# A change to a kernel

A Trainium2 kernel in raw Bass. Each change is traced through the code before it is run; then its result is given, and at the end why.

## The inputs

From the reference program:

~~~python
kernel_name = 'mk_prb_d2_jaxref_r8_5e99e5'
~~~

The reference program's inputs, by name, type and shape:

~~~text
L0_attn_x: float32 [8, 1024, 128]
L0_attn_g1: float32 [128]
L0_attn_b1: float32 [128]
L0_attn_Wqkv_a: float32 [128, 384]
L0_attn_bqkv_a: float32 [384]
L0_attn_Wp_a: float32 [128, 128]
L0_attn_bp_a: float32 [128]
L0_attn_Wqkv_s: float32 [128, 384]
L0_attn_bqkv_s: float32 [384]
L0_attn_Wo_s: float32 [128, 128]
L0_attn_bo_s: float32 [128]
L0_attn_Wo: float32 [128, 128]
L0_attn_bo: float32 [128]
L0_attn_gm: float32 [128]
L0_attn_bm: float32 [128]
L0_attn_W1: float32 [128, 512]
L0_attn_b1m: float32 [512]
L0_attn_W2: float32 [512, 128]
L0_attn_b2m: float32 [128]
L0_ffn_router_w: float32 [128, 8]
L0_ffn_router_b: float32 [8]
L0_ffn_w1: float32 [8, 128, 256]
L0_ffn_b1: float32 [8, 256]
L0_ffn_w2: float32 [8, 256, 128]
L0_ffn_b2: float32 [8, 128]
L1_attn_Wg_w: float32 [128, 128]
L1_attn_Wg_b: float32 [128]
L1_attn_Wr_w: float32 [128, 128]
L1_attn_Wr_b: float32 [128]
L1_attn_Wk_w: float32 [128, 128]
L1_attn_Wk_b: float32 [128]
L1_attn_Wv_w: float32 [128, 128]
L1_attn_Wv_b: float32 [128]
L1_attn_Wo_w: float32 [128, 128]
L1_attn_Wo_b: float32 [128]
L1_attn_mg: float32 [128]
L1_attn_mr: float32 [128]
L1_attn_mk: float32 [128]
L1_attn_mv: float32 [128]
L1_attn_w: float32 [16, 8]
L1_attn_u: float32 [16, 8]
L1_ffn_router_w: float32 [8, 128]
L1_ffn_w1: float32 [8, 128, 512]
L1_ffn_w2: float32 [8, 512, 128]
~~~

## The kernel

This version passes the check below. Parts that the changes do not touch are left out, as marked.

~~~python
from contextlib import ExitStack
import concourse.bass as bass
from concourse import mybir
ALU = mybir.AluOpType
ACT = mybir.ActivationFunctionType
F32 = mybir.dt.float32
BF16 = mybir.dt.bfloat16
U32 = mybir.dt.uint32
I32 = mybir.dt.int32
AX_X = mybir.AxisListType.X
P = 128
GT = 4
GC = GT * P
# ... lines 14 to 16 left out
ARENA = 18880
REG = 16384
def build(nc, I, out):
    B, L, D = I["L0_attn_x"].shape
    H = I["L1_attn_w"].shape[0]
    E = D // H
    TILES = B * L // P
    NG = TILES // GT
    EX = I["L0_ffn_w1"].shape[0]
    F0 = I["L0_ffn_w1"].shape[2]
    F1 = I["L1_ffn_w1"].shape[2]
    FM = I["L0_attn_W1"].shape[1]
    C0, C1, CM = F0 // P, F1 // P, FM // P
# ... lines 30 to 36 left out
    NT = 2 * TILES + EX
    XR = 8
    assert NT % XR == 0 and REG >= B * L + P * EX
    hT_d = nc.dram_tensor("hT_d", [NG, P, GC], F32, kind="Internal").ap()
    xs_d = [nc.dram_tensor(f"xs_d{i}", [EX * REG, D], F32, kind="Internal").ap() for i in range(2)]
# ... lines 42 to 44 left out
    with ExitStack() as ctx:
        def sb(name, shape, dt=F32):
            return ctx.enter_context(nc.sbuf_tensor(name, shape, dt))
        def sem(name):
            return ctx.enter_context(nc.semaphore(name))
        X = sb("X", [P, TILES, D])
# ... lines 51 to 54 left out
        cum = [sb(f"cum{i}", [P, (1 + i) * GT + 1, EX]) for i in range(2)]
        prod = sb("prod", [P, 2, 2 * GT, EX])
        dtmp = sb("dtmp", [P, 2, 2 * GT])
        ones = sb("ones", [P, P])
        ebase = sb("ebase", [P, EX])
# ... lines 60 to 84 left out
        fb1 = sb("fb1", [P, EX, C0])
# ... lines 86 to 97 left out
        big = [sb(f"big{i}", [P, H * GC // 2]) for i in range(4)]
# ... lines 99 to 119 left out
        used = [0]
        def carve(*shape, dt=F32):
            n = 1
            for d in shape:
                n *= d
            w = n if dt == F32 else (n + 1) // 2
            a = arena[:, used[0]:used[0] + w]
            used[0] += w
            assert used[0] <= ARENA, used[0]
            if dt != F32:
                a = a.bitcast(dt)
            if len(shape) == 2:
                a = a.rearrange("p (a b) -> p a b", a=shape[0])
            if len(shape) == 3:
                a = a.rearrange("p (a b c) -> p a b c", a=shape[0], b=shape[1])
            return a
# ... lines 136 to 144 left out
        used[0] = 0
# ... lines 146 to 171 left out
        used[0] = 0
        xT = carve(L + 4)
        DF = carve(2, GC)
        MX = [big[2][:, i * 4 * GC:(i + 1) * 4 * GC].rearrange("p (c t) -> p c t", c=4) for i in range(2)]
        YN = [[big[3][:, (2 * i + q) * GC:(2 * i + q + 1) * GC].rearrange("p (j f) -> p j f", j=GT) for q in range(2)] for i in range(2)]
# ... lines 177 to 181 left out
        RW = carve(GC)
        SQ = carve(GC)
# ... lines 184 to 210 stand in the diff
        assert used[0] <= ARENA, used
        ring = [ctx.enter_context(nc.psum_tensor(f"ring{i}", [P, 2, GC], F32)) for i in range(2)]
# ... lines 213 to 215 left out
        psY = ctx.enter_context(nc.psum_tensor("psY", [P, GC], F32))
        SETUP = 5
        N_CONSTS = 43
        START = 64
        counters = []
        def counter(name):
            counters.append(sem(name))
            return counters[-1]
        class S:
            dturn = counter("dturn")
            dfree = counter("dfree")
            aturn = counter("aturn")
            afree = counter("afree")
# ... lines 229 to 234 left out
            hn = counter("hn")
# ... lines 236 to 266 left out
            ols = counter("ols")
# ... lines 268 to 301 left out
            facc = counter("facc")
            fact = counter("fact")
            fdown = counter("fdown")
            fup = counter("fup")
            rank = [counter("rank0"), counter("rank1")]
            dread = counter("dread")
            cum = [counter("cum0"), counter("cum1")]
            dest = [counter("dest0"), counter("dest1")]
# ... lines 310 to 315 stand in the diff
            tbl = counter("tbl")
            tab = counter("tab")
            ytab = counter("ytab")
            gath = [sem(f"gath{i}") for i in range(4)]
            comb = counter("comb")
            xs = [counter(f"xs{i}") for i in range(8)]
            ys = [counter("ys0"), counter("ys1")]
            xtp = counter("xtp")
            xt = counter("xt")
            wu = counter("wu")
            wd = counter("wd")
            mup = counter("mup")
            mact = counter("mact")
            mdn = counter("mdn")
            my = counter("my")
            hT_out = [counter("hT_out0"), counter("hT_out1")]
            sent = [counter("sent0"), counter("sent1")]
            fx = [counter("fx0"), counter("fx1")]
# ... lines 334 to 346 left out
            waits_alone = sem("waits_alone")
            ffnw = [sem("ffnw0"), sem("ffnw1")]
        def h_e(ap):
            return ap.rearrange("p (h e) -> p h e", e=E)
        N2 = NG // 2
# ... lines 352 to 358 left out
        def first(t):
# ... lines 360 to 372 left out
        dturn, aturn = {}, {}
        for g in PERIODS:
            for j in range(GT):
                for q in range(8):
# ... lines 377 to 383 left out
                    if 0 <= t - 1 < TILES and q in (4, 6):
                        dturn["lo"[q // 2 - 2], t - 1] = len(dturn)
                    if preps(g):
                        if at == (0, 7) or at == (1, 1):
                            aturn["p", n, j] = len(aturn)
                        if at >= (1, 3) and at <= (1, 6):
                            aturn["p", n, q - 1] = len(aturn)
                        if at == (1, 2) or at >= (1, 7) and at <= (2, 2):
                            dturn["p", n, 8 * j + q - 10] = len(dturn)
                        if at == (3, 0):
# ... lines 394 to 399 stand in the diff
        W1 = big[3][:, EX * DW:EX * DW + FM].rearrange("p (c f) -> p c f", c=CM)
# ... lines 401 to 429 stand in the diff
                for c in range(2):
                    m = T.matmul(ring[i][:, c, :], W1[:, 2 * i + c, :], fx[par], start=True, stop=True)
                m.then_inc(S.fup, 1)
            def down(g, par):
                pe.wait_ge(S.fact, 4 * g + 4 + START)
                pe.wait_ge(S.facc, g - 1 + START)
                for j in range(GT):
                    for c in range(CM):
                        T.matmul(psO[par][:, j, :], HS[par][:, c, j * P:(j + 1) * P], W2[:, c, :], start=(c == 0), stop=False)
                    m = T.matmul(psO[par][:, j, :], ones_row[:, :], b2m_row[:, :], start=False, stop=True)
                m.then_inc(S.fdown, 1)
# ... lines 441 to 452 left out
            down(NG - 1, 1)
        def mlp_act(act):
            V = nc.scalar
            with act.Fori(0, N2) as b:
                for par in range(2):
                    g = 2 * b + par
                    act.wait_ge(S.fdown, g - 1 + START)
                    for i in range(2):
                        act.wait_ge(S.fup, 2 * g + i + 1 + START)
# ... lines 462 to 476 stand in the diff
            base = (tiles + 1) * n + START
            c = cum[layer]
            if layer == 0 and n > 0:
                pool.wait_ge(S.dturn, dturn["r", n - 1] + 1 + START)
            if layer == 1:
                pool.wait_ge(S.rank[1], n + START)
            pool.sem_inc(S.waits_alone, 1)
            V.tensor_copy(c[:, 0, :], c[:, tiles, :]).then_inc(S.cum[layer], 1)
            pool.wait_ge(S.rt1 if layer else S.rt0, osum_at)
            pool.sem_inc(S.waits_alone, 1)
# ... lines 487 to 496 left out
        def destinations(dve, layer, n, o, read):
            V = nc.vector
            tiles = (1 + layer) * GT
            base = 4 * n + START
# ... lines 501 to 505 left out
        def destinations_end(dve, layer, n):
            V = nc.vector
            tiles = (1 + layer) * GT
            base = 4 * n + START
# ... lines 510 to 517 left out
        def scatter(pool, layer, n, slot, src):
# ... lines 519 to 521 left out
            for k in range(2):
                for j in range(tiles):
                    nc.gpsimd.indirect_dma_start(out=xs_d[layer][:, :],
                                                 out_offset=bass.IndirectOffsetOnAxis(ap=didx[layer][slot][:, k, j:j + 1], axis=0),
                                                 in_=src(j), in_offset=None).then_inc(S.scat[layer][slot], 16)
        def clear_ends(pool, layer):
            pool.wait_ge(S.zero, 2 * layer + 2 + START)
            pool.sem_inc(S.waits_alone, 1)
            for e in range(EX):
                nc.gpsimd.indirect_dma_start(out=xs_d[layer][:, :], out_offset=bass.IndirectOffsetOnAxis(ap=zidx[:, e:e + 1], axis=0),
                                             in_=prod[:, :, :, :].rearrange("p a b c -> p (a b c)"), in_offset=None).then_inc(S.zeros, 16)
        def totals(pe, layer, bank):
            T = nc.tensor
            n = (NG, B)[layer]
# ... lines 536 to 587 stand in the diff
                sp.wait_ge(S.scat[layer][q], 16 * TILES)
# ... lines 589 to 609 stand in the diff
        def moe_pool(pool, layer):
            V = nc.gpsimd
            first = NT * layer
# ... lines 613 to 630 stand in the diff
            early(0, 0, 0)
            early(1, 1, 0)
            middle(0, 0)
# ... lines 634 to 647 stand in the diff
            first = NT * layer
            chunks = CH[layer]
            def turn(i, s, k):
                pe.wait_ge(S.xs[s], 16 * (NT // XR * layer + k + 1) + START)
                pe.wait_ge(S.xt, first + i - 1 + START)
                T.transpose(ring[1][:, s % 2, 0:P], XB[:, s, :], ident[:, :]).then_inc(S.xtp, 1)
            def up(i, s):
                pe.wait_ge(S.xt, first + i + 1 + START)
# ... lines 656 to 689 stand in the diff
            def features(i, s, k):
                dve.wait_ge(S.xtp, first + i + 1 + START)
                dve.wait_ge(S.mup, first + i - 1 + START)
                V.tensor_copy(XTm[s % 2], ring[1][:, s % 2, 0:P]).then_inc(S.xt, 1)
            def result(i, s, k):
                dve.wait_ge(S.mdn, first + i + 1 + START)
# ... lines 696 to 702 stand in the diff
                pass
            moe_steps(dve, features, nothing, result)
        def gather(pool, layer, n, dst, slot, released):
            pool.wait_ge(S.comb, released)
            pool.sem_inc(S.waits_alone, 1)
            for k in range(2):
# ... lines 709 to 715 stand in the diff
            dve.wait_ge(S.gath[slot], 128 * count)
            for k in range(2):
                if k == 1:
                    dve.wait_ge(S.comb, 8 * (NG * layer + n) + 4 + START)
                for j in range(GT):
                    t = GT * n + j
                    V.scalar_tensor_tensor(out=X[:, t, :], in0=src[:, k, j, :], scalar=wk[layer][:, t, k:k + 1], in1=X[:, t, :],
                                           op0=ALU.mult, op1=ALU.add).then_inc(S.comb, 1)
        def tail_sp(sp):
            for n in range(NG):
                sp.wait_ge(S.comb, 8 * (NG + n + 1) + START)
                sp.sem_inc(S.waits_alone, 1)
                sp.dma_start(out_d[n], X[:, n * GT:(n + 1) * GT, :]).then_inc(S.out, 16)
            sp.wait_ge(S.out, 16 * NG)
        def tail_pool(pool):
            for q in range(2):
                pool.wait_ge(S.ys[q], 16 * (NT // 2) + START)
                pool.sem_inc(S.waits_alone, 1)
            pool.wait_ge(S.ytab, 2 + START)
            pool.sem_inc(S.waits_alone, 1)
            for n in range(NG):
# ... lines 737 to 743 stand in the diff
        def mixer_order(prologue, batch):
# ... lines 745 to 750 stand in the diff
                pool.wait_ge(S.lnc, 12 * n + 8 + START)
                pool.sem_inc(S.waits_alone, 1)
                V.tensor_scalar(rstd, mv[:, :, 1], EPS, 1.0, ALU.add, ALU.mult).then_inc(S.lnc_rstd, 1)
                pool.wait_ge(S.lnc_rstd, 2 * n + 1 + START)
                pool.sem_inc(S.waits_alone, 1)
                V.tensor_tensor(rstd, rstd, half[:, :], ALU.pow).then_inc(S.lnc_rstd, 1)
            def differences(b):
                pool.wait_ge(S.xT, 2 * b + 2 + START)
                pool.sem_inc(S.waits_alone, 1)
                pool.wait_ge(S.xT0, b + 1 + START)
                pool.sem_inc(S.waits_alone, 1)
                for q in range(2):
                    V.tensor_tensor(DF[:, q, :], xT[:, 1 + q * GC:1 + (q + 1) * GC], xT[:, q * GC:(q + 1) * GC], ALU.subtract)\
                        .then_inc(S.diff, 1)
            def gate(n, q):
                pool.wait_ge(S.cs, n + 1 + START)
                pool.sem_inc(S.waits_alone, 1)
                pool.wait_ge(S.rs, n + 2 - q + START)
                pool.sem_inc(S.waits_alone, 1)
# ... lines 770 to 802 stand in the diff
        def mixer_act(act):
            V = nc.scalar
            def features(n, q):
# ... lines 806 to 808 left out
                if q == 1:
                    act.wait_ge(S.xT, n + 1 + START)
                    V.activation(xT[:, 0:1], xT[:, L:L + 1], ACT.Copy).then_inc(S.xT0, 1)
# ... lines 812 to 844 left out
                V.activation(RS, RS, ACT.Exp, scale=-0.5).then_inc(S.rs, 2)
            mixer_order(prologue, batch)
# ... lines 847 to 853 stand in the diff
                    V.bn_stats(st6[:, j, :], X[:, bass.ds(n * GT + j, 1), :].rearrange("p a d -> p (a d)")).then_inc(S.lnc, 1)
                dve.wait_ge(S.lnc, 12 * n + 4 + START)
                dve.sem_inc(S.waits_alone, 1)
# ... lines 857 to 896 left out
            def add(n):
                dve.wait_ge(S.mo, n + 1 + START)
                xg = X[:, bass.ds(n * GT, GT), :]
# ... lines 900 to 906 left out
            def batch(b, follows, more):
# ... lines 908 to 928 left out
                destinations(dve, 1, b, psY[:, 160:160 + 2 * GT * EX], S.dread)
                dve.wait_ge(S.dread, b + 1 + START)
                destinations_end(dve, 1, b)
                centred(n + 1, 1)
# ... lines 933 to 939 stand in the diff
            T = nc.tensor
            def features(n, q):
# ... lines 942 to 984 left out
            def batch(b, follows, more):
# ... lines 986 to 998 left out
                rank_of(pe, 1, b, psY[:, 160:160 + 2 * GT * EX]).then_inc(S.rank[1], 1)
                centre(n + 1)
                if more:
                    router(n + 2, 0, b + 1)
# ... lines 1003 to 1048 stand in the diff
            pass
        def state_of(t):
# ... lines 1051 to 1055 left out
        def _(sp):
            def load(dst, src, scattered=False):
                sp.dma_start(dst, src, allow_slow_non_contiguous=scattered).then_inc(S.loaded, 16)
                n_load[0] += 16
# ... lines 1060 to 1092 left out
            def stack(n, pair):
                s, par = n % 3, n % 2
# ... lines 1095 to 1103 left out
                row = 0
# ... lines 1105 to 1121 left out
            def hidden_store(n):
                sp.wait_ge(S.hT, n + 1 + START)
                sp.dma_start(hT_d[n], hT).then_inc(S.hT_out[n % 2], 16)
            def first_weights():
                sp.wait_ge(S.aturn, aturn["s", TILES - GT, 7] + 1 + START)
                sp.dma_start(w_up[0][:, :, 0:F0], I["L0_ffn_w1"].rearrange("e d f -> d e f")).then_inc(S.ffnw[0], 16)
                for c in range(C0):
                    sp.dma_start(w_dn[0][:, :, c * D:(c + 1) * D], I["L0_ffn_w2"][:, c * P:(c + 1) * P, :].rearrange("e f d -> f e d"))\
                        .then_inc(S.ffnw[0], 16)
                sp.dma_start(w_dn[0][:, :, F0:F0 + D], I["L0_ffn_b2"].partition_broadcast(P)).then_inc(S.ffnw[0], 16)
                sp.dma_start(W1, I["L0_attn_W1"].rearrange("d (c f) -> d c f", c=CM)).then_inc(S.ffnw[0], 16)
                sp.dma_start(W2, I["L0_attn_W2"].rearrange("(c f) d -> f c d", c=CM)).then_inc(S.ffnw[0], 16)
            def residuals(a, b):
                sp.wait_ge(S.xres_out, 16 * b + START)
                for n in range(a, b):
                    sp.dma_start(X[:, n * GT:(n + 1) * GT, :], xr_d[n]).then_inc(S.xload, 16)
            tokens(0)
            for g in PERIODS:
                if g > 0:
                    residual_load(g - 1)
                if g + 3 < NG:
# ... lines 1143 to 1148 stand in the diff
                    stack(g + 2, 0)
                if g == NG - 1:
                    residuals(0, NG - 2)
# ... lines 1152 to 1160 left out
        def _(pool):
            V = nc.gpsimd
            done = 0
# ... lines 1164 to 1211 left out
            def norm(n):
                base = 6 * n + START
# ... lines 1214 to 1284 left out
            def dispatch(n, i):
# ... lines 1286 to 1290 left out
                nc.gpsimd.indirect_dma_start(out=xs_d[0][:, :], out_offset=bass.IndirectOffsetOnAxis(ap=didx[0][n % 2][:, k, j:j + 1], axis=0),
                                             in_=XN[n % 4][:, j, :], in_offset=None).then_inc(S.scat[0][n % 2], 16)
            def select(t, q):
                w = PB[q % 4]
                pool.wait_ge(S.afree, aturn["s", t, q] + 1 + START)
                if first(t):
                    own = w.rearrange("p a b c -> p (a b c)")[:, 0:2 * P].rearrange("p (a c) -> p a c", a=2)
                else:
                    own = w[:, :, 1, :]
                    V.affine_select(out=w[:, :, 0, :], in_=w[:, :, 0, :], compare_op=ALU.is_gt, fill=0.0, base=0, pattern=[[0, 2], [-1, P]],
# ... lines 1301 to 1306 stand in the diff
                    t = GT * g + j
                    for q in range(8):
                        at = j, q
                        if attends(g) and q % 2 == 0 and q > 0:
# ... lines 1311 to 1316 stand in the diff
                            if at == (0, 3):
                                norm(n)
# ... lines 1319 to 1358 left out
        def _(act):
# ... lines 1360 to 1377 left out
            def bank(*key):
                act.wait_ge(S.aturn, aturn[key] + 1 + START)
                return ring[1][:, aturn[key] % 2, :]
# ... lines 1381 to 1552 left out
        def _(dve):
# ... lines 1554 to 1580 left out
            def bank(*key):
                dve.wait_ge(S.dturn, dturn[key] + 1 + START)
                return ring[0][:, dturn[key] % 2, :]
# ... lines 1584 to 1684 left out
            for g in PERIODS:
                n = g + 2
                for j in range(GT):
                    t = GT * g + j
                    for q in range(8):
# ... lines 1690 to 1710 left out
                        if preps(g):
# ... lines 1712 to 1740 left out
                                route_weights(dve, S.rt0, n, 0)
                            if at == (3, 0):
# ... lines 1743 to 1748 stand in the diff
            T = nc.tensor
            pe.wait_ge(S.loaded, n_load[0])
            pe.wait_ge(S.consts, N_CONSTS)
            for i in range(8):
                m = T.transpose(ring[i // 4][:, 0, :].rearrange("p (a b) -> p a b", a=GT)[:, i % 4, :], wsq[:, i, :], ident[:, :])
            m.then_inc(S.wT, 1)
            T.transpose(psY[:, 0:EX], rw1r[:, :], ident[0:EX, 0:EX])
# ... lines 1756 to 1770 left out
            def dbank(*key):
                pe.wait_ge(S.dfree, dturn[key] - 1 + START)
                return ring[0][:, dturn[key] % 2, :]
# ... lines 1774 to 1931 left out
            for g in PERIODS:
                n = g + 2
                for j in range(GT):
                    t = GT * g + j
                    for q in range(8):
# ... lines 1937 to 1968 left out
                        if preps(g):
# ... lines 1970 to 1979 left out
                            if at == (3, 0):
# ... lines 1981 to 1986 stand in the diff
    import numpy as _np
# ... lines 1988 to 1991 left out
    arrays, I = {}, {}
    for name in inputs:
        a = _np.ascontiguousarray(inputs[name])
        arrays[f"in_{name}_dram"] = a
        I[name] = nc.dram_tensor(f"in_{name}_dram", a.shape, _mybir.dt.from_np(a.dtype), kind="ExternalInput").ap()
# ... lines 1997 to 2001 left out
~~~

## The check

Each version is built for the chip and then run in the instruction-level simulator with its race detector on. The run must end, and the outputs must be finite and agree with the reference within bounds. A version can fail by a data race, a semaphore race, a deadlock, NaN or inf, wrong values, a read of memory that it has not written, or a refusal by the build. The simulator fills memory that was never written with NaN and refuses most reads of bytes that still belong to an earlier tile.

## Change 1, to the kernel above

~~~diff
--- before.py
+++ after.py
@@ -184,27 +184,25 @@
         CS = carve(2, GC)
         RS = carve(2, GC)
         OT = carve(2, GC)
-        GB = [carve(2, GT, P) for _ in range(2)]
+        GB = [big[2][:, i * 2 * GC:(i + 1) * 2 * GC].rearrange("p (k j f) -> p k j f", k=2, j=GT) for i in range(4)]
         GL = [big[3][:, i * 2 * GC:(i + 1) * 2 * GC].rearrange("p (k j f) -> p k j f", k=2, j=GT) for i in range(4)]
         XB = DF.rearrange("p q (a t) -> p (q a) t", t=P)
         XTm = [carve(P) for _ in range(2)]
         HM = [carve(GC) for _ in range(2)]
-        WBU = [carve(GC) for _ in range(2)]
-        WBD = [carve(GC) for _ in range(2)]
+        WBU = [carve(GC) for _ in range(4)]
+        WBD = [carve(GC) for _ in range(4)]
         YB = [carve(2, P) for _ in range(2)]
-        i128 = carve(NT)
-        eidf = carve(NT)
-        xoff = carve(NT)
-        ttmp = carve(NT)
-        tab = carve(2 * NT).bitcast(I32).rearrange("p (a n) -> p a n", a=2)
-        ti = carve(EX).bitcast(I32)
-        szf = carve(EX)
-        last = carve(1)
-        gap = carve(EX)
-        cend = carve(EX)
-        yacc = carve(2, TILES)
-        ytmp = carve(2, TILES)
-        ytab = [carve(2 * TILES).bitcast(U32).rearrange("p (k t) -> p k t", k=2) for _ in range(2)]
+        def tables_at(place):
+            used[0] = place
+            a = {k: carve(NT) for k in ("i128", "eidf", "xoff", "ttmp")}
+            a["tab"] = carve(2 * NT).bitcast(I32).rearrange("p (a n) -> p a n", a=2)
+            a["ti"] = carve(EX).bitcast(I32)
+            a.update({k: carve(EX) for k in ("szf", "gap", "cend")})
+            a["last"] = carve(1)
+            a.update({k: carve(2, TILES) for k in ("yacc", "ytmp")})
+            a["ytab"] = carve(2 * TILES).bitcast(U32).rearrange("p (k t) -> p k t", k=2)
+            return a
+        TB = [tables_at(L + 4 + 12 * GC), tables_at(used[0])]
         used[0] = L + 4 + 2 * GC
         fx = [carve(GC) for _ in range(2)]
         HS = [carve(4, GC) for _ in range(2)]
@@ -310,6 +308,8 @@
             scat = [[sem("scat00"), sem("scat01")], [sem("scat10"), sem("scat11")]]
             scattered = counter("scattered")
             total = counter("total")
+            tsize = counter("tsize")
+            fbias = sem("fbias")
             tabi = counter("tabi")
             zero = counter("zero")
             zeros = sem("zeros")
@@ -394,6 +394,8 @@
                             dturn["r", n] = len(dturn)
                     if maxes(g) and at == (3, 5):
                         aturn["m", g + 1] = len(aturn)
+                    if g == NG - 1 and at == (2, 0):
+                        dturn["z", 0] = len(dturn)
         UW, DW = F0 + C0, F0 + D
         w_up = [big[2][:, 0:EX * UW].rearrange("p (e f) -> p e f", e=EX), big[0][:, :].rearrange("p (e f) -> p e f", e=EX)]
         w_dn = [big[3][:, 0:EX * DW].rearrange("p (e f) -> p e f", e=EX), big[1][:, :].rearrange("p (e f) -> p e f", e=EX)]
@@ -401,29 +403,30 @@
         W2 = big[3][:, EX * DW + FM:EX * DW + 2 * FM].rearrange("p (c d) -> p c d", c=CM)
         psO = [psA, psL]
         CH = [C0, C1]
-        def mlp_sp(sp):
+        def mlp_load(sp, g, par):
+            sp.wait_ge(S.fup, 2 * (g - 1) + START)
+            sp.sem_inc(S.waits_alone, 1)
+            sp.dma_start(fx[par], hT_d[g]).then_inc(S.fx[par], 16)
+        def mlp_first(sp):
             for q in range(2):
                 sp.wait_ge(S.hT_out[q], 16 * N2 + START)
                 sp.sem_inc(S.waits_alone, 1)
                 sp.wait_ge(S.scat[0][q], 16 * TILES)
                 sp.sem_inc(S.waits_alone, 1)
-            def load(g, par):
-                sp.wait_ge(S.fup, 2 * (g - 1) + START)
-                sp.sem_inc(S.waits_alone, 1)
-                sp.dma_start(fx[par], hT_d[g]).then_inc(S.fx[par], 16)
-            load(0, 0)
-            load(1, 1)
+            mlp_load(sp, 0, 0)
+            mlp_load(sp, 1, 1)
+        def mlp_sp(sp):
             sp.dma_start(w_up[1], I["L1_ffn_w1"].rearrange("e d f -> d e f")).then_inc(S.ffnw[1], 16)
             sp.dma_start(w_dn[1].rearrange("p e (c d) -> p e c d", c=C1), I["L1_ffn_w2"].rearrange("e (c f) d -> f e c d", c=C1))\
                 .then_inc(S.ffnw[1], 16)
             with sp.Fori(1, N2) as b:
-                load(2 * b, 0)
-                load(2 * b + 1, 1)
+                mlp_load(sp, 2 * b, 0)
+                mlp_load(sp, 2 * b + 1, 1)
         def mlp_pe(pe):
             T = nc.tensor
-            pe.wait_ge(S.dfree, len(dturn) + START)
-            pe.wait_ge(S.afree, len(aturn) + START)
-            pe.wait_ge(S.ols, TILES + START)
+            pe.wait_ge(S.mact, 2 * NT + START)
+            pe.wait_ge(S.xt, NT + START)
+            pe.wait_ge(S.my, NT + START)
             pe.wait_ge(S.ffnw[0], 96)
             def up(g, par, i):
                 pe.wait_ge(S.fact, 2 * (2 * g + i - 1) + START)
@@ -462,15 +465,18 @@
                         for c in range(2):
                             V.activation(HS[par][:, 2 * i + c, :], ring[i][:, c, :], ACT.Gelu, bias=b1m[:, 2 * i + c:2 * i + c + 1])\
                                 .then_inc(S.fact, 1)
+        MERGED = 3 * NG // 4
         def mlp_dve(dve):
             V = nc.vector
             dve.wait_ge(S.xload, 16 * NG + START)
-            with dve.Fori(0, N2) as b:
-                for par in range(2):
-                    g = 2 * b + par
-                    dve.wait_ge(S.fdown, g + 1 + START)
-                    xg = X[:, bass.ds(g * GT, GT), :]
-                    V.tensor_tensor(xg, psO[par][:, :, :], xg, ALU.add).then_inc(S.facc, 1)
+            for g in range(NG):
+                dve.wait_ge(S.fdown, g + 1 + START)
+                xg = X[:, g * GT:(g + 1) * GT, :]
+                V.tensor_tensor(xg, psO[g % 2][:, :, :], xg, ALU.add).then_inc(S.facc, 1)
+                for n in range(MERGED * g // NG, MERGED * (g + 1) // NG):
+                    dve.wait_ge(S.facc, n + 1 + START)
+                    combine(dve, 0, n, GB[n % 4], n % 4, n // 4 + 1)
+            dve.wait_ge(S.facc, NG + START)
         def cumulate(pool, layer, n, osum_at):
             V = nc.gpsimd
             tiles = (1 + layer) * GT
@@ -536,52 +542,67 @@
             tiles = (1 + layer) * GT
             pe.wait_ge(S.cum[layer], (tiles + 1) * n + START)
             pe.wait_ge(S.dest[layer], 4 * n + START)
-            T.matmul(bank[:, 0:EX], ones[:, :], cum[layer][:, tiles, :], start=True, stop=True).then_inc(S.total, 1)
-        TBL = 45
-        def tables(dve, layer, bank):
+            return T.matmul(bank[:, 0:EX], ones[:, :], cum[layer][:, tiles, :], start=True, stop=True)
+        TBL = 44
+        def tables_start(dve, layer, bank, read):
             V = nc.vector
-            at = [START + layer * TBL]
-            def step(m, sem=None):
-                m.then_inc(S.tbl, 1)
-                at[0] += 1
-            def done():
-                dve.wait_ge(S.tbl, at[0])
-            dve.wait_ge(S.total, layer + 1 + START)
+            a, at = TB[layer], START + layer * TBL
             V.memset(prod[:, :, :, :], 0.0).then_inc(S.zero, 1)
             V.tensor_scalar(zidx[:, :], bank[:, 0:EX], pcol[:, 0:1], None, ALU.add).then_inc(S.zero, 1)
-            step(V.tensor_scalar(last, bank[:, EX - 1:EX], 1.0, None, ALU.add))
-            step(V.scalar_tensor_tensor(out=ti, in0=bank[:, 0:EX], scalar=float(P - 1), in1=ebase[:, :], op0=ALU.add, op1=ALU.subtract))
-            done()
-            step(V.tensor_scalar(ti, ti, 7, 7, ALU.logical_shift_right, ALU.logical_shift_left))
-            done()
-            step(V.tensor_copy(szf, ti))
-            done()
-            step(V.tensor_tensor_scan(cend, ones[:, 0:EX], szf, 0.0, ALU.mult, ALU.add))
-            step(V.tensor_scalar(gap, szf, -1.0, float(REG), ALU.mult, ALU.add))
-            step(V.memset(eidf, 0.0))
-            step(V.tensor_copy(xoff, i128))
-            done()
-            for e in range(EX - 1):
-                step(V.tensor_scalar(ttmp, i128, cend[:, e:e + 1], gap[:, e:e + 1], ALU.is_ge, ALU.mult))
-                step(V.scalar_tensor_tensor(out=eidf, in0=i128, scalar=cend[:, e:e + 1], in1=eidf, op0=ALU.is_ge, op1=ALU.add))
-                done()
-                step(V.tensor_tensor(xoff, xoff, ttmp, ALU.add))
-                done()
-            step(V.tensor_scalar(tab[:, 0, :], xoff, last, None, ALU.min))
-            V.tensor_copy(tab[:, 1, :], eidf).then_inc(S.tab, 1)
-            done()
-            step(V.tensor_copy(yacc, dt[layer][:, :, :]))
-            done()
-            for e in range(1, EX):
-                step(V.scalar_tensor_tensor(out=ytmp, in0=dt[layer][:, :, :], scalar=float(e * REG),
-                                            in1=gap[:, e - 1:e].unsqueeze(2).to_broadcast([P, 2, TILES]), op0=ALU.is_ge, op1=ALU.mult))
-                done()
-                step(V.tensor_tensor(yacc, yacc, ytmp, ALU.subtract))
-                done()
-            V.tensor_copy(ytab[layer][:, :, :], yacc).then_inc(S.ytab, 1)
-            assert at[0] == START + (layer + 1) * TBL, at
-        def moe_sp(sp, layer):
-            first = NT * layer
+            V.tensor_scalar(a["last"], bank[:, EX - 1:EX], 1.0, None, ALU.add).then_inc(S.tbl, 1)
+            V.scalar_tensor_tensor(out=a["ti"], in0=bank[:, 0:EX], scalar=float(P - 1), in1=ebase[:, :], op0=ALU.add, op1=ALU.subtract)\
+                .then_inc(read, 1)
+            V.tensor_copy(a["xoff"], a["i128"]).then_inc(S.tbl, 1)
+            V.memset(a["eidf"], 0.0).then_inc(S.tbl, 1)
+        def tables_sizes(dve, layer):
+            V = nc.vector
+            a, at = TB[layer], START + layer * TBL + 3
+            V.tensor_scalar(a["ti"], a["ti"], 7, 7, ALU.logical_shift_right, ALU.logical_shift_left).then_inc(S.tbl, 1)
+            dve.wait_ge(S.tbl, at + 1)
+            V.tensor_copy(a["szf"], a["ti"]).then_inc(S.tbl, 1)
+            dve.wait_ge(S.tbl, at + 2)
+            V.tensor_tensor_scan(a["cend"], ones[:, 0:EX], a["szf"], 0.0, ALU.mult, ALU.add).then_inc(S.tbl, 1)
+            V.tensor_scalar(a["gap"], a["szf"], -1.0, float(REG), ALU.mult, ALU.add).then_inc(S.tbl, 1)
+        def tables_expert(dve, layer, e):
+            V = nc.vector
+            a, at = TB[layer], START + layer * TBL + 7 + 3 * e
+            dve.wait_ge(S.tbl, at)
+            V.tensor_scalar(a["ttmp"], a["i128"], a["cend"][:, e:e + 1], a["gap"][:, e:e + 1], ALU.is_ge, ALU.mult).then_inc(S.tbl, 1)
+            V.scalar_tensor_tensor(out=a["eidf"], in0=a["i128"], scalar=a["cend"][:, e:e + 1], in1=a["eidf"], op0=ALU.is_ge, op1=ALU.add)\
+                .then_inc(S.tbl, 1)
+            dve.wait_ge(S.tbl, at + 1)
+            V.tensor_tensor(a["xoff"], a["xoff"], a["ttmp"], ALU.add).then_inc(S.tbl, 1)
+        def tables_end(dve, layer):
+            V = nc.vector
+            a, at = TB[layer], START + layer * TBL + 28
+            dve.wait_ge(S.tbl, at)
+            V.tensor_scalar(a["tab"][:, 0, :], a["xoff"], a["last"], None, ALU.min).then_inc(S.tbl, 1)
+            V.tensor_copy(a["tab"][:, 1, :], a["eidf"]).then_inc(S.tab, 1)
+            V.tensor_copy(a["yacc"], dt[layer][:, :, :]).then_inc(S.tbl, 1)
+        def tables_rows(dve, layer, e):
+            V = nc.vector
+            a, at = TB[layer], START + layer * TBL + 30 + 2 * (e - 1)
+            dve.wait_ge(S.tbl, at)
+            V.scalar_tensor_tensor(out=a["ytmp"], in0=dt[layer][:, :, :], scalar=float(e * REG),
+                                   in1=a["gap"][:, e - 1:e].unsqueeze(2).to_broadcast([P, 2, TILES]), op0=ALU.is_ge, op1=ALU.mult)\
+                .then_inc(S.tbl, 1)
+            dve.wait_ge(S.tbl, at + 1)
+            V.tensor_tensor(a["yacc"], a["yacc"], a["ytmp"], ALU.subtract).then_inc(S.tbl, 1)
+            if e == EX - 1:
+                dve.wait_ge(S.tbl, at + 2)
+                V.tensor_copy(a["ytab"], a["yacc"]).then_inc(S.ytab, 1)
+        def row_numbers(pool, layer):
+            V = nc.gpsimd
+            a = TB[layer]
+            V.iota(a["ttmp"].bitcast(I32), pattern=[[P, NT]], base=0, channel_multiplier=0).then_inc(S.tabi, 1)
+            pool.wait_ge(S.tabi, 2 * layer + 1 + START)
+            V.tensor_copy(a["i128"], a["ttmp"].bitcast(I32)).then_inc(S.tabi, 1)
+        def moe_load(sp, layer, i, s):
+            sp.wait_ge(S.xtp, NT * layer + i - XR + 1 + START)
+            sp.sem_inc(S.waits_alone, 1)
+            row = sp.value_load(TB[layer]["tab"][0:1, 0, bass.ds(i, 1)], min_val=0, max_val=EX * REG - P)
+            sp.dma_start(XB[:, s, :], xs_d[layer][bass.ds(row, P), :]).then_inc(S.xs[s], 16)
+        def moe_first(sp, layer):
             sp.wait_ge(S.tab, layer + 1 + START)
             sp.sem_inc(S.waits_alone, 1)
             for q in range(2):
@@ -589,21 +610,18 @@
                 sp.sem_inc(S.waits_alone, 1)
             sp.wait_ge(S.zeros, 16 * EX * (layer + 1))
             sp.sem_inc(S.waits_alone, 1)
-            def load(i, s):
-                sp.wait_ge(S.xtp, first + i - XR + 1 + START)
-                sp.sem_inc(S.waits_alone, 1)
-                row = sp.value_load(tab[0:1, 0, bass.ds(i, 1)], min_val=0, max_val=EX * REG - P)
-                sp.dma_start(XB[:, s, :], xs_d[layer][bass.ds(row, P), :]).then_inc(S.xs[s], 16)
+            for s in range(XR):
+                moe_load(sp, layer, s, s)
+        def moe_sp(sp, layer):
+            first = NT * layer
             def store(i, s):
                 sp.wait_ge(S.my, first + i + 2 + START)
                 sp.sem_inc(S.waits_alone, 1)
                 sp.dma_start(ys_d[layer].rearrange("(t p) d -> p t d", p=P)[:, bass.ds(i, 2), :], YB[s]).then_inc(S.ys[s], 16)
-            for s in range(XR):
-                load(s, s)
             with sp.Fori(0, NT // XR - 1) as k:
                 for s in range(0, XR, 2):
-                    load(XR * k + XR + s, s)
-                    load(XR * k + XR + s + 1, s + 1)
+                    moe_load(sp, layer, XR * k + XR + s, s)
+                    moe_load(sp, layer, XR * k + XR + s + 1, s + 1)
                     store(XR * k + s, s // 2 % 2)
             for s in range(0, XR, 2):
                 store(NT - XR + s, s // 2 % 2)
@@ -613,18 +631,18 @@
             uw, dw = (UW, F1)[layer], (DW, F1)[layer]
             pool.wait_ge(S.tab, layer + 1 + START)
             pool.sem_inc(S.waits_alone, 1)
-            with pool.Fori(0, NT // 2) as k:
-                for s in range(2):
-                    i = 2 * k + s
-                    e = pool.value_load(tab[0:1, 1, bass.ds(i, 1)], min_val=0, max_val=EX - 1)
-                    pool.wait_ge(S.mup, first + i - 1 + START)
+            with pool.Fori(0, NT // 4) as k:
+                for s in range(4):
+                    i = 4 * k + s
+                    e = pool.value_load(TB[layer]["tab"][0:1, 1, bass.ds(i, 1)], min_val=0, max_val=EX - 1)
+                    pool.wait_ge(S.mup, first + i - 3 + START)
                     pool.sem_inc(S.waits_alone, 1)
-                    pool.wait_ge(S.mact, 2 * (first + i - 1) + START)
+                    pool.wait_ge(S.mact, 2 * (first + i - 3) + START)
                     pool.sem_inc(S.waits_alone, 1)
                     V.tensor_copy(WBU[s][:, 0:uw], w_up[layer][:, bass.ds(e, 1), :].rearrange("p a f -> p (a f)")).then_inc(S.wu, 1)
-                    pool.wait_ge(S.mdn, first + i - 1 + START)
+                    pool.wait_ge(S.mdn, first + i - 3 + START)
                     pool.sem_inc(S.waits_alone, 1)
-                    pool.wait_ge(S.my, first + i - 1 + START)
+                    pool.wait_ge(S.my, first + i - 3 + START)
                     pool.sem_inc(S.waits_alone, 1)
                     V.tensor_copy(WBD[s][:, 0:dw], w_dn[layer][:, bass.ds(e, 1), :].rearrange("p a f -> p (a f)")).then_inc(S.wd, 1)
         def moe_steps(eng, early, middle, late):
@@ -634,14 +652,14 @@
             with eng.Fori(0, NT // XR - 1) as k:
                 for s in range(XR):
                     early(XR * k + s + 2, (s + 2) % XR, k + (s + 2) // XR)
-                    middle(XR * k + s + 1, (s + 1) % 2)
+                    middle(XR * k + s + 1, (s + 1) % 4)
                     late(XR * k + s, s, k)
             k = NT // XR - 1
             for s in range(XR):
                 if s + 2 < XR:
                     early(XR * k + s + 2, s + 2, k)
                 if s + 1 < XR:
-                    middle(XR * k + s + 1, (s + 1) % 2)
+                    middle(XR * k + s + 1, (s + 1) % 4)
                 late(XR * k + s, s, k)
         def moe_pe(pe, layer):
             T = nc.tensor
@@ -656,34 +674,35 @@
                 pe.wait_ge(S.wu, first + i + 1 + START)
                 pe.wait_ge(S.mact, 2 * (first + i - 1) + START)
                 for c in range(chunks):
-                    m = T.matmul(ring[0][:, s, c * P:(c + 1) * P], WBU[s][:, c * P:(c + 1) * P], XTm[s], start=True, stop=True)
+                    m = T.matmul(ring[0][:, s % 2, c * P:(c + 1) * P], WBU[s][:, c * P:(c + 1) * P], XTm[s % 2], start=True, stop=True)
                 m.then_inc(S.mup, 1)
             def down(i, s, k):
                 pe.wait_ge(S.mact, 2 * (first + i + 1) + START)
                 pe.wait_ge(S.wd, first + i + 1 + START)
                 pe.wait_ge(S.my, first + i - 1 + START)
                 for c in range(chunks):
-                    m = T.matmul(psO[s % 2][:, 0, :], HM[s % 2][:, c * P:(c + 1) * P], WBD[s % 2][:, c * P:(c + 1) * P],
+                    m = T.matmul(psO[s % 2][:, 0, :], HM[s % 2][:, c * P:(c + 1) * P], WBD[s % 4][:, c * P:(c + 1) * P],
                                  start=(c == 0), stop=(c == chunks - 1))
                 m.then_inc(S.mdn, 1)
             if layer == 0:
-                pe.wait_ge(S.fact, 4 * NG + START)
-                pe.wait_ge(S.facc, NG + START)
+                pe.wait_ge(S.dfree, len(dturn) + START)
+                pe.wait_ge(S.afree, len(aturn) + START)
+                pe.wait_ge(S.ols, TILES + START)
             moe_steps(pe, turn, up, down)
         def moe_act(act, layer):
             V = nc.scalar
             first = NT * layer
-            with act.Fori(0, NT // 2) as k:
-                for s in range(2):
-                    i = 2 * k + s
+            with act.Fori(0, NT // 4) as k:
+                for s in range(4):
+                    i = 4 * k + s
                     act.wait_ge(S.mup, first + i + 1 + START)
                     act.wait_ge(S.mdn, first + i - 1 + START)
                     if layer == 0:
                         for c in range(C0):
-                            V.activation(HM[s][:, c * P:(c + 1) * P], ring[0][:, s, c * P:(c + 1) * P], ACT.Relu,
+                            V.activation(HM[s % 2][:, c * P:(c + 1) * P], ring[0][:, s % 2, c * P:(c + 1) * P], ACT.Relu,
                                          bias=WBU[s][:, F0 + c:F0 + c + 1]).then_inc(S.mact, 1)
                     else:
-                        V.activation(HM[s], ring[0][:, s, :], ACT.Gelu).then_inc(S.mact, 2)
+                        V.activation(HM[s % 2], ring[0][:, s % 2, :], ACT.Gelu).then_inc(S.mact, 2)
         def moe_dve(dve, layer):
             V = nc.vector
             first = NT * layer
@@ -696,7 +715,7 @@
                 dve.wait_ge(S.ys[s // 2 % 2], 16 * (NT // 4 * layer + 2 * k + s // 4) + START)
                 y = YB[s // 2 % 2][:, s % 2, :]
                 if layer == 0:
-                    V.tensor_tensor(y, psO[s % 2][:, 0, :], WBD[s % 2][:, F0:F0 + D], ALU.add).then_inc(S.my, 1)
+                    V.tensor_tensor(y, psO[s % 2][:, 0, :], WBD[s % 4][:, F0:F0 + D], ALU.add).then_inc(S.my, 1)
                 else:
                     V.tensor_copy(y, psO[s % 2][:, 0, :]).then_inc(S.my, 1)
             def nothing(i, s):
@@ -709,7 +728,7 @@
                 for j in range(GT):
                     t = GT * n + j
                     nc.gpsimd.indirect_dma_start(out=dst[:, k, j, :], out_offset=None, in_=ys_d[layer][:, :],
-                                                 in_offset=bass.IndirectOffsetOnAxis(ap=ytab[layer][:, k, t:t + 1], axis=0))\
+                                                 in_offset=bass.IndirectOffsetOnAxis(ap=TB[layer]["ytab"][:, k, t:t + 1], axis=0))\
                         .then_inc(S.gath[slot], 16)
         def combine(dve, layer, n, src, slot, count):
             V = nc.vector
@@ -737,7 +756,7 @@
                 gather(pool, 1, n, GL[n % 4], n % 4, 8 * (NG + n - 3) + START)
         def tail_dve(dve):
             for n in range(NG):
-                combine(dve, 1, n, GL[n % 4], n % 4, (8 if n % 4 < 2 else 0) + n // 4 + 1)
+                combine(dve, 1, n, GL[n % 4], n % 4, NG // 4 + n // 4 + 1)
         psAf = psA[:, :, :].rearrange("p a b -> p (a b)")
         psLf = psL[:, :, :].rearrange("p a b -> p (a b)")
         psTf = psT[:, :, :].rearrange("p a b -> p (a b)")
@@ -745,6 +764,16 @@
             prologue()
             for b in range(B):
                 batch(b, b > 0, b < B - 1)
+        def fetch(pool, n):
+            gather(pool, 0, n, GB[n % 4], n % 4, 8 * (n - 3) + START)
+        def gather_pool(pool):
+            for q in range(2):
+                pool.wait_ge(S.ys[q], 16 * (NT // 4) + START)
+                pool.sem_inc(S.waits_alone, 1)
+            pool.wait_ge(S.ytab, 1 + START)
+            pool.sem_inc(S.waits_alone, 1)
+            for n in range(MERGED):
+                fetch(pool, n)
         def mixer_pool(pool):
             V = nc.gpsimd
             def rstd_of(n):
@@ -770,33 +799,22 @@
                 pool.wait_ge(S.mo, n - 1 + START)
                 pool.sem_inc(S.waits_alone, 1)
                 V.tensor_tensor(OT[:, q, :], CS[:, q, :], RS[:, q, :], ALU.mult).then_inc(S.ot, 1)
-            def fetch(n):
-                gather(pool, 0, n, GB[n % 2], n % 2, 8 * (n - 1) + START)
             def prologue():
-                for q in range(2):
-                    pool.wait_ge(S.ys[q], 16 * (NT // 4) + START)
-                    pool.sem_inc(S.waits_alone, 1)
-                pool.wait_ge(S.ytab, 1 + START)
-                pool.sem_inc(S.waits_alone, 1)
-                for n in range(2):
-                    fetch(n)
                 for n in range(2):
                     rstd_of(n)
-                    fetch(n + 2)
                 differences(0)
+                row_numbers(pool, 1)
             def batch(b, follows, more):
                 n = 2 * b
                 if more:
                     rstd_of(n + 2)
-                    if n + 4 < NG:
-                        fetch(n + 4)
                 cumulate(pool, 1, b, 29 * b + 25 + START)
                 if more:
                     rstd_of(n + 3)
                     differences(b + 1)
                 gate(n, 0)
-                if n + 5 < NG:
-                    fetch(n + 5)
+                for m in range(MERGED + n, min(MERGED + n + 2, NG)):
+                    fetch(pool, m)
                 scatter(pool, 1, b, b % 2, lambda j: YN[b % 2][j // GT][:, j % GT, :])
                 gate(n + 1, 1)
             mixer_order(prologue, batch)
@@ -847,7 +865,8 @@
         def mixer_dve(dve):
             V = nc.vector
             def merge(n):
-                combine(dve, 0, n, GB[n % 2], n % 2, n // 2 + 1)
+                if n >= MERGED:
+                    combine(dve, 0, n, GB[n % 4], n % 4, n // 4 + 1)
             def norm_stats(n):
                 dve.wait_ge(S.comb, 8 * n + 8 + START)
                 for j in range(GT):
@@ -933,7 +952,16 @@
                 if more:
                     mix(n + 2, 0)
             mixer_order(prologue, batch)
-            tables(dve, 1, psY)
+            dve.wait_ge(S.total, 1 + START)
+            dve.wait_ge(S.tabi, 4 + START)
+            tables_start(dve, 1, psY, S.tsize)
+            dve.wait_ge(S.tsize, 1 + START)
+            tables_sizes(dve, 1)
+            for e in range(EX - 1):
+                tables_expert(dve, 1, e)
+            tables_end(dve, 1)
+            for e in range(1, EX):
+                tables_rows(dve, 1, e)
             add(2 * B - 2)
             add(2 * B - 1)
         def mixer_pe(pe):
@@ -1003,46 +1031,38 @@
                     router(n + 3, 1, b + 1)
                 variance(n + 1)
             mixer_order(prologue, batch)
-            totals(pe, 1, psY)
+            totals(pe, 1, psY).then_inc(S.total, 1)
             output(2 * B - 2, 0, False)
             output(2 * B - 1, 1, False)
         def sp_rest(sp):
+            mlp_first(sp)
+            moe_sp(sp, 0)
             mlp_sp(sp)
-            moe_sp(sp, 0)
+            moe_first(sp, 1)
             moe_sp(sp, 1)
             tail_sp(sp)
         def pool_rest(pool):
-            V = nc.gpsimd
-            pool.wait_ge(S.ffnw[0], 64)
-            V.tensor_copy(w_up[0][:, :, F0:F0 + C0], fb1[:, :, :]).then_inc(S.tabi, 1)
-            pool.wait_ge(S.hn, 4 * NG + START)
-            V.iota(ttmp.bitcast(I32), pattern=[[P, NT]], base=0, channel_multiplier=0).then_inc(S.tabi, 1)
-            pool.wait_ge(S.tabi, 2 + START)
-            V.tensor_copy(i128, ttmp.bitcast(I32)).then_inc(S.tabi, 1)
-            clear_ends(pool, 0)
             moe_pool(pool, 0)
+            gather_pool(pool)
             mixer_pool(pool)
             clear_ends(pool, 1)
             pool.wait_ge(S.ffnw[1], 32)
             moe_pool(pool, 1)
             tail_pool(pool)
         def act_rest(act):
+            moe_act(act, 0)
             mlp_act(act)
-            moe_act(act, 0)
             mixer_act(act)
             moe_act(act, 1)
         def dve_rest(dve):
-            dve.wait_ge(S.tabi, 3 + START)
-            tables(dve, 0, psY)
+            moe_dve(dve, 0)
             mlp_dve(dve)
-            moe_dve(dve, 0)
             mixer_dve(dve)
             moe_dve(dve, 1)
             tail_dve(dve)
         def pe_rest(pe):
-            totals(pe, 0, psY)
+            moe_pe(pe, 0)
             mlp_pe(pe)
-            moe_pe(pe, 0)
             mixer_pe(pe)
             moe_pe(pe, 1)
         def nothing(*group):
@@ -1143,6 +1163,8 @@
                     tokens(g + 3)
                 if g == NG - 1:
                     first_weights()
+                if g == NG:
+                    moe_first(sp, 0)
                 if g > 0:
                     residual_store(g - 1)
                 if preps(g):
@@ -1301,6 +1323,9 @@
                                     channel_multiplier=1).then_inc(S.selb, 1)
                 V.affine_select(out=own, in_=own, compare_op=ALU.is_ge, fill=0.0, base=0, pattern=[[0, 2], [1, P]],
                                 channel_multiplier=-1).then_inc(S.selp, 1)
+            def expert_biases():
+                pool.wait_ge(S.ffnw[0], 64)
+                V.tensor_copy(w_up[0][:, :, F0:F0 + C0], fb1[:, :, :]).then_inc(S.fbias, 1)
             for g in PERIODS:
                 n = g + 2
                 for j in range(GT):
@@ -1311,6 +1336,12 @@
                             select(t, q - 1)
                         if 0 <= t - 1 < TILES and q == 0:
                             select(t - 1, 7)
+                        if g == NG - 1 and at == (0, 1):
+                            row_numbers(pool, 0)
+                        if g == NG - 1 and at == (2, 5):
+                            clear_ends(pool, 0)
+                        if g == NG and at == (0, 1):
+                            expert_biases()
                         if 0 <= n - 1 < NG and j < 2 and q % 2 == 1:
                             dispatch(n - 1, 4 * j + q // 2)
                         if preps(g):
@@ -1743,6 +1774,18 @@
                                 dispatch(n)
                         if maxes(g) and at == (3, 3):
                             max_rows(g + 1)
+                        if g == NG - 1 and at == (2, 0):
+                            dve.wait_ge(S.tabi, 2 + START)
+                            tables_start(dve, 0, bank("z", 0), S.dfree)
+                        if g == NG - 1 and at == (2, 1):
+                            dve.wait_ge(S.dfree, dturn["z", 0] + 1 + START)
+                            tables_sizes(dve, 0)
+                        if g == NG - 1 and at >= (2, 1) and at <= (2, 7):
+                            tables_expert(dve, 0, q - 1)
+                        if g == NG - 1 and at == (3, 0):
+                            tables_end(dve, 0)
+                        if g == NG - 1 and at >= (3, 1):
+                            tables_rows(dve, 0, q)
             dve_rest(dve)
         @block.tensor
         def _(pe):
@@ -1981,6 +2024,8 @@
                                 ranks(n)
                         if maxes(g) and at == (3, 5):
                             minus_rows(g + 1)
+                        if g == NG - 1 and at == (2, 0):
+                            totals(pe, 0, dbank("z", 0)).then_inc(S.dturn, 1)
             pe_rest(pe)
 _OUTS = [((8, 1024, 128), 'float32')]
 def kernel(**inputs):
~~~

### Trace

1. Hunks in order.
- Carve: `GB` moves from the arena to four slots of `big[2]`. `WBU`/`WBD` go from 2 to 4 buffers. The tables become `TB[0]`, at `L + 4 + 12 * GC`, and `TB[1]`.
- Counter `tsize` and semaphore `fbias` are added, and a `dturn["z", 0]` turn.
- `mlp_sp` is split into `mlp_load`, `mlp_first` and `mlp_sp`. The start waits of `mlp_pe` change.
- `mlp_dve` is unrolled and combines `n < MERGED`.
- `tables` is split into pieces, TBL 44. `row_numbers`, `moe_load` and `moe_first` are new.
- MoE weights use four slots; `moe_pe`, `moe_act` and `moe_dve` index with `% 2` and `% 4`.
- Gather, combine and tail get new slot counts. `gather_pool` is new, `fetch` moves out of `mixer_pool`, and the mixer fetches only n = 12 to 15.
- The `*_rest` orders put MoE 0 before the MLP. Layer 0's tables move into period NG-1, `expert_biases` and `moe_first` into period NG.

2. Sizes. The output is (8, 1024, 128), so TILES = 64 and NG = 16, with N2 = 8 and MERGED = 12. The old TBL of 45 fits EX = 8: 2 + 1 + 1 + 4 + 7·3 + 1 + 1 + 7·2 = 45. NT is then 136, divisible by 8 and by 4. Layer 1 takes `HM[s % 2]` whole, GC = 512 wide, so C1 = 4 and F1 = 512. `w_up[1]` is all of `big[0]` viewed as 8 experts of 512 columns, so each `big` is 4096 words.

3. Does the new TBL hold? Start gives 3 steps (`last`, `xoff`, `eidf`), sizes 4, experts 21, end 2 (`tab` row 0, `yacc`), rows 14. The sum is 44. Offsets 3, 7, 28 and 30 match. `ti` has its own signal, and both callers wait on it: `S.dfree, dturn["z", 0] + 1` and `S.tsize, 1`. Inside an expert, `xoff` waits for `at + 1`, that is for `ttmp`; the next expert waits for all three. The table arithmetic is ordered.

4. Four weight slots. In layer 0, for i = 0 to 3 the wait `S.mup, first + i - 3` is already met by START. For i = 4, slot 0 needs mup 1, mact 2, mdn 1 and my 1, which are the readers of item 0. The last item, 135, uses slot 3 and waits for 132, that is items 0 to 131. `middle` receives `(s + 1) % 4`; XR = 8 is a multiple of 4, so slots agree with i % 4. `up` takes `ring[0][:, s % 2]` and `XTm[s % 2]`, the same parity as `features`. Slots and parities are consistent.

5. MoE 0 before the MLP. PE waits on dfree, afree and ols before MoE 0, and on mact 2·136, xt 136 and my 136 before the MLP. `ffnw[0] >= 96` is waited for by PE only in the MLP; in MoE 0 the Pool copies wait on `S.tab` and `fbias` exists for the bias copy. Whether Pool waits for the `w_dn[0]` loads (four of C0 = 1 or 2 pieces plus others) rests partly on `expert_biases`, which waits only for 64 of 96. The load list gives 16·(1 + C0 + 1 + 2), so 96 means C0 = 2, and 64 covers w_up, two w_dn pieces and b2 by count. All six DMAs share the semaphore, though, and completion across DMAs is not FIFO; the Trainium skill's DMA page says two DMAs in flight on one semaphore can let a count pass early. The old code had the same 64 wait and PE's 96, while its `moe_pool` waited only for `S.tab`. This is a doubt, not settled here.

6. Gather counts. Layer 0 puts n = 0 to 15 in slot n % 4, four gathers of 8·16 = 128 each. Combine waits for 128·(n//4 + 1); layer 1 starts at NG//4 = 4 more. `fetch(n)` waits comb 8·(n - 3), the release of slot n - 4. The slot protocol is right between gathers and combines.

7. Who else owns `big[2]`? The unchanged line reads `MX = [big[2][:, i * 4 * GC:(i + 1) * 4 * GC]... for i in range(2)]`: MX[0] is words 0 to 2047, MX[1] words 2048 to 4095. `GB[i] = big[2][:, i * 2 * GC:(i + 1) * 2 * GC]`: GB[0] and GB[1] lie on MX[0], GB[2] and GB[3] on MX[1]. Formerly GB was carved from the arena, apart from MX. `w_up[0]` is also there, but `gather_pool` waits for `S.ys[q]` 16·34, every store of MoE 0, so its readers are finished.

8. Does the overlap matter for n < 12? Those are combined inside `mlp_dve`, which ends with `dve.wait_ge(S.facc, NG + START)` before `mixer_dve`. DVE's mixer writes follow these combines in its queue, and a wait that covers these combines, likely in the left-out lines, separates the first twelve groups from MX.

9. Does it matter for n = 12 to 15? Batch 0 of `mixer_pool` runs `for m in range(MERGED + n, min(MERGED + n + 2, NG))`, so m = 12 and 13: gathers into GB[0] and GB[1], all of MX[0]. Batch 1 gives m = 14 and 15: all of MX[1]. Their release waits are comb 72 and 80, then 88 and 96, already met by the end of `mlp_dve`.

10. When are they consumed? `merge(n)` skips n < 12. Pool's `rstd_of(n + 2)` and `rstd_of(n + 3)` in each batch, and the old `fetch(n + 4)` waiting for comb 8·(n + 3), put merge at two groups per batch, so merge(12) belongs near batch 5. The gathered rows must therefore sit in `big[2]` for about four batches.

11. Is MX idle meanwhile? `mix(n + 2, 0)` stands at the end of DVE's batch under `if more`, and MX, two buffers of 4·GC beside `xT` and `DF`, is the mixer's per-half buffer. The body of `mix` is left out; its name and this unchanged place in the mixer section point to it writing MX[q] each batch. At the end of batch 0, mix(2, 0) would write MX[0] while or after gathers 12 and 13 land there. The printed wait on `S.gath[0]` for group 12 is in `combine`, reached only at merge(12). No printed line makes MX writes wait for the gather, nor the gather for MX's readers, beyond `gate`'s waits for `cs` and `rs`, which concern earlier products.

12. Remaining: `TB[0]` at word 7172 starts where `HS` ends (L + 4 + 12·GC), clear of MLP buffers; its other neighbours depend on lines 146 to 171 and 177 to 181, left out.

13. Weighing: the certain overlap is GB with MX in `big[2]` during mixer batches 0 and 1. Gather DMAs and DVE/PE accesses to MX share bytes with no semaphore between them. Wrong values would follow too, but the race is expected to be reported first. The step 5 doubt would also be a race or a semaphore race.

Verdict before the run: it fails with a data race (chance of passing: 13 in 100).

### Result

The version failed with a semaphore race.

~~~text
SemaphoreRace: Pool (I-4494) waits for semaphore $248 ffnw0 >= 64, which can be met by SP (I-856) (incremented it to 16), SP (I-857) (incremented it to 32), SP (I-858) (incremented it to 48), SP (I-859) (incremented it to 64) and also by SP (I-858) (incremented it to 48), SP (I-859) (incremented it to 64), SP (I-860) (incremented it to 80), SP (I-861) (incremented it to 96): on hardware the wait may pass after either.
~~~

## Trying a fix

SP adds 16 for each of six DMAs, I-856 to I-861, to `ffnw0`: `w_up[0]`, two pieces of `w_dn[0]`, their bias, then `W1` and `W2`. Nothing orders the last two after Pool's wait or after the first four, so I-858 to I-861 can also supply 64. The change set this off by placing `expert_biases` in period NG. The wait must count 96. The copy's `S.fbias` is also never waited for, although `moe_pool` reads those columns; one wait is added as a safeguard. Steps 7 to 11 add a separate fault: groups 12 to 15 are gathered over `MX` during the mixer, long before their merge. Merging all NG groups in `mlp_dve` ends every use of `GB` before DVE reaches the mixer, and needs no arena space.

~~~diff
--- before.py
+++ after.py
@@ -466,5 +466,5 @@
                             V.activation(HS[par][:, 2 * i + c, :], ring[i][:, c, :], ACT.Gelu, bias=b1m[:, 2 * i + c:2 * i + c + 1])\
                                 .then_inc(S.fact, 1)
-        MERGED = 3 * NG // 4
+        MERGED = NG
         def mlp_dve(dve):
             V = nc.vector
@@ -1043,4 +1043,6 @@
             tail_sp(sp)
         def pool_rest(pool):
+            pool.wait_ge(S.fbias, 1)
+            pool.sem_inc(S.waits_alone, 1)
             moe_pool(pool, 0)
             gather_pool(pool)
@@ -1325,5 +1327,5 @@
                                 channel_multiplier=-1).then_inc(S.selp, 1)
             def expert_biases():
-                pool.wait_ge(S.ffnw[0], 64)
+                pool.wait_ge(S.ffnw[0], 96)
                 V.tensor_copy(w_up[0][:, :, F0:F0 + C0], fb1[:, :, :]).then_inc(S.fbias, 1)
             for g in PERIODS:
~~~

At 96 every increment of `ffnw0` is counted, so no other set can meet the wait, and no load depends on that Pool copy. With `MERGED = NG` each slot still gets four groups in layer 0, so the counts of `gath` and `comb` hold and the mixer's fetch range is empty. The risk is a fault hidden so far: `TB[0]`, `XB` or `prod` may meet buffers of the attention periods in left-out lines. That keeps the odds moderate. Chance of passing: 60 in 100.

The patched version failed with a data race.

~~~text
RaceCondition: Single-core race (core 0)
WRITE(arena) without proper synchronization with prior op WRITE(arena) which is Activation instruction #1457, but this WRITE is only synchronized with Activation instructions through #1456.
Prior Instruction I-9799 : ACT Activation wait:S[ot]>=78 out=[dt.float32@arena_set+8708:[[18880, 128], [1, 512]]] in=[dt.float32@psL_set:[[512, 128], [1, 512]], dt.float32@eps_col_set:[[1, 128], [1, 1]], 1, 0] func=ActivationFunctionType.Ln  update:S[lnv]++1
Current Instruction I-16520 : DVE TensorCopy out=[dt.float32@arena_set+8677:[[18880, 128], [1, 136]]] in=[dt.float32@arena_set+8405:[[18880, 128], [1, 136]]]  update:S[tbl]++1
~~~

### A second try, on top of the first

The first faults are gone: no wait on `ffnw0` is reported, and another fault that they hid now shows in layer 1's tables. The DVE copy I-16520 reads `i128` at word 8405 and writes `xoff` at 8677 to 8812. ACT's I-9799 wrote words 8708 to 9219, likely half of `RS`. The list `[tables_at(L + 4 + 12 * GC), tables_at(used[0])]` runs its first call before it reads `used[0]`. That call carves 1233 words from 7172 and leaves `used[0]` at 8405, inside the mixer's buffers, so row numbers written in the prologue could also be overwritten. `TB[1]` must start past `YB`, where only MoE buffers precede it. Reading both places before either call supplies that; a DVE wait would leave the overwriting.

~~~diff
--- before.py
+++ after.py
@@ -203,5 +203,5 @@
             a["ytab"] = carve(2 * TILES).bitcast(U32).rearrange("p (k t) -> p k t", k=2)
             return a
-        TB = [tables_at(L + 4 + 12 * GC), tables_at(used[0])]
+        TB = [tables_at(place) for place in (L + 4 + 12 * GC, used[0])]
         used[0] = L + 4 + 2 * GC
         fx = [carve(GC) for _ in range(2)]
~~~

The tuple keeps the end of `YB` as the second place, so `TB[1]` shares no word with the mixer's buffers or with layer 1's MoE buffers. With `RS` near word 8708, `OT` ends by about 10756 and `YB` by about 16644; 1233 more words stay below 18880. The run already passed the earlier phases up to the end of the mixer. What remains is a hidden fault in MoE 1 or the tail, or wrong values. Chance of passing: 85 in 100.

The patched version passed the check.

The run confirms both fault repairs together, though not on a chip. The `TB` line cures the second fault. The `ffnw[0]` count of 96 also holds Pool for `W1` and `W2`. `MERGED = NG` gives up the merges during the mixer; that line and the `fbias` wait were proven by no run alone, and the `MX` argument guesses at left-out lines. "where only MoE buffers precede it" is false: `CS`, `RS` and `OT` precede `YB` too.

## Why change 1 failed

A wait that the engine's earlier waits do not already show to be met is safe against a DMA increment that it did not count only if that increment is ordered after the wait, or after the increments that it counted. The increments of `W1` and `W2` are ordered after neither. The Trainium skill's DMA page gives the reason on the chip: DMAs that share a semaphore finish independently, so one can fill another's count. No printed line orders them in the earlier kernel either; its wait stood in `pool_rest`, likely behind a left-out wait that showed all six landed.

The second fault has its own rule: Python evaluates list elements from left to right, so an argument that reads shared state sees what the element before it left there. The old tables were carved once, after `YB`.

Pool's `WBU` and `WBD` copies of `w_up[0]` and `w_dn[0]` have no other printed wait for these loads, and could read stale weights on a chip only if the left-out lines held none either.

The trace in hindsight. Step 5 reached the first fault and set it aside with "The old code had the same 64 wait" and "not settled here". It did not ask what moving the wait to `at == (0, 1)` takes away. Step 13 ranked it below the `big[2]` overlap and left its kind open; a wait that different increments can meet is a semaphore race.

Step 12 placed `TB[0]` but never computed where `TB[1]` starts, and so missed the second fault.

The word overlap of `GB` and `MX` in steps 7 and 9 is right, but the word "certain" in step 13 rests on a left-out body of `mix`. No run reported that overlap, and the patched version avoids it without showing that it was a fault.

To carry over. When a change moves a wait nearer to its DMAs, add up every DMA on that semaphore that may be in flight together with those that the wait counts; a threshold below that total does not identify the first transfers, even if the same wait passed in a later position. When a carve resets a shared offset, work out the start of each later carve in evaluation order.
